# A change to a kernel

A Trainium2 kernel in raw Bass. Each change is traced through the code before it is run; then its result is given, and at the end why.

## The inputs

The reference program's inputs, by name, type and shape:

~~~text
x: float32 [4096, 128]
adj: float32 [4096, 4096]
L0_gnn_h0: float32 [4096, 128]
L0_gnn_a: float32 [256, 1]
L0_gnn_temp: float32 [5]
L0_ffn_W_in: float32 [128, 644]
L0_ffn_conv_w: float32 [384, 4]
L0_ffn_conv_b: float32 [384]
L0_ffn_dt_bias: float32 [4]
L0_ffn_A_log: float32 [4]
L0_ffn_D: float32 [4]
L0_ffn_norm_w: float32 [256]
L0_ffn_W_out: float32 [256, 128]
L0_ffn_W_lin: float32 [128, 128]
L0_ffn_b_lin: float32 [128]
~~~

## The kernel

This version passes the check below. Parts that the changes do not touch are left out, as marked.

~~~python
from contextlib import ExitStack
import numpy as np
import concourse.bass as bass
from concourse import mybir
F32 = mybir.dt.float32
F32R = mybir.dt.float32r
BF16 = mybir.dt.bfloat16
I8 = mybir.dt.int8
ALU = mybir.AluOpType
ACT = mybir.ActivationFunctionType
AX_X = mybir.AxisListType.X
P = 128
SHIFT = 30.0
THRESH = 1e-06
EPS = 1e-05
SLOPE = 0.2
def gnn_ffn_kernel(nc, x, adj, h0, a, temp, W_in, conv_w, conv_b, dt_bias, A_log, D, norm_w, W_out, W_lin, b_lin, out):
    N, F = x.shape
    NT = N // P
    IT = 4
    NG = NT // IT
    JB = 8
    NB = NT // JB
    BLOCKS = IT * NB
    JH = NT // BLOCKS
    XC = F + 2
    MASKS = 4
# ... lines 28 to 34 left out
    code_dram = nc.dram_tensor("edge_codes", (NT, P, NT * P), I8, kind="Internal").ap()
    with ExitStack() as ctx:
        def sb(name, shape, dt=F32):
            return ctx.enter_context(nc.sbuf_tensor(name, shape, dt))
        def sem(name):
# ... lines 40 to 57 stand in the diff
        a_col = sb("a_col", [P, 1])
        a2_row = sb("a2_row", [P, F])
        a1_wide = sb("a1_wide", [P, P])
        col_mean = sb("col_mean", [P, F])
# ... lines 62 to 69 left out
        colw = sb("colw", [P, 2, NT, 2])
        roww = sb("roww", [P, NT, 2])
        hcol = sb("hcol", [P, 2, NT])
        coef = sb("coef", [P, 12])
        acc_s = sb("acc_s", [P, 2, 2, XC])
        ps_sum = sb("ps_sum", [P, 2, 2, XC])
        q_c = sb("q_c", [P, 2, 2])
        k_one = sb("k_one", [P, 2, 1])
        num = sb("num", [P, XC])
        small = sb("small", [P, 24])
        row_out = sb("row_out", [P, NT, 4])
        featw = sb("featw", [P, 2, F])
# ... lines 82 to 88 stand in the diff
            if q % 3 == 0:
                return y_buffer(side)
            at = ((q - 1) * 2 + side) * JB * F
            return xnT[:, at:at + JB * F].rearrange("p (t c) -> p t c", c=F)
        class Space:
            def __init__(self, flat):
                self.flat, self.at = flat, 0
            def take(self, *shape):
                n = 1
                for d in shape:
                    n *= d
                assert self.at + n <= self.flat.shape[1], shape
                v = self.flat[:, self.at:self.at + n]
                self.at += n
                if len(shape) == 1:
                    return v
# ... lines 105 to 115 stand in the diff
        DS = (conv_w.shape[0] - DI) // 2
        TAPS = conv_w.shape[1]
        CB = conv_w.shape[0] // P
        KB = DI // P
        w_zdt = rows_space.take(DI + NH)
        w_xbc = rows_space.take(CB * P)
        w_out = rows_space.take(KB, P)
        w_outT = rows_space.take(KB, P)
        w_lin = rows_space.take(P)
        w_comb = rows_space.take(KB, P)
        conv_wt = rows_space.take(CB, TAPS)
        conv_bt = rows_space.take(CB)
        normw = rows_space.take(KB)
        b_row = rows_space.take(P)
        dt_b = rows_space.take(NH)
        a_row = rows_space.take(NH)
        d_col = rows_space.take(KB)
# ... lines 133 to 151 left out
        after = edge_space.take(P)
# ... lines 153 to 158 left out
        skip_w = adj_space.take(KB, P)
# ... lines 160 to 168 left out
        ps = [psum(f"ps{i}", [P, 512]) for i in range(4)]
        accA = [psum(f"accA{i}", [P, 512]) for i in range(2)]
        accC = [psum(f"accC{i}", [P, 512]) for i in range(2)]
        names = """x_in0 x_in1 x_in2 x_in3 small_in temp_in const_ready stats_done rstd_done norm_done norm_late dots_done xT_done xT_copied
            f1col_done sums_done negf_ready fmax_done spread_done shift_done bias_ready ycol_hi ycol_done yA_prod yA_hi yA_done yC_prod yC_hi yC_done roww_done featsum_done colw_done f1_done f1_copied ysum_done colmean_done coef_done
            a1_ready adj_in0 adj_in1 adj_in2 adj_in3 signed tr_done coded maskA_ready maskC_ready mm_done acc_read summed
            spilled scaled_done feat_done pch vch codes_in0 codes_in1 codes_in2 codes_in3 y2_prod y2_prod_pool y2_hi y2_done
            rowx_in0 rowx_in1 base_done x1_done x1b_done stored0 stored1 w_in w_ready w_turned w_copied w_mult w_done
# ... lines 177 to 183 stand in the diff
        LEAD = 2
        SLOTS = 4
# ... lines 186 to 207 left out
        points = top / 2 * (1 - np.cos(np.pi * (np.arange(64) + 0.5) / 64))
        log_c = [float(c) for c in np.polynomial.Polynomial.fit(points, series(points), 5, domain=[0, top]).convert().coef]
# ... lines 210 to 215 stand in the diff
                sp.dma_start(xn[:, k * TPC:(k + 1) * TPC, :], x_v[:, k * TPC:(k + 1) * TPC, :]).then_inc(S[f"x_in{k}"], 16)
            load_x(0)
            load_x(1)
            sp.dma_start(a2_row[:], a[F:2 * F].rearrange("f o -> o f").broadcast_to([P, F])).then_inc(S["small_in"], 16)
            sp.dma_start(a_col[:], a[0:F]).then_inc(S["small_in"], 16)
            load_x(2)
            load_x(3)
            def load_adj(G, h, wait=True):
                row = sp.snap(G) if not isinstance(G, int) else G
                if wait:
                    sp.wait_ge(S["signed"], G * BLOCKS + (h - 3))
                src = adj_v[bass.ds(row, 1), :, :, h * JH * P:(h + 1) * JH * P].rearrange("g p i j -> (g p) i j")
                sp.dma_start(adj_in[:, h % 4], src).then_inc(S[f"adj_in{h % 4}"], 16)
            def spill(G, par):
# ... lines 230 to 236 stand in the diff
            for h in range(4, BLOCKS):
                load_adj(0, h)
# ... lines 239 to 250 left out
            def load_codes(T, k):
                row = sp.snap(T) if not isinstance(T, int) else T
                if not isinstance(T, int) or T >= SLOTS:
# ... lines 254 to 267 stand in the diff
            sp.dma_start(w_xbc, W_in[:, DI:zw]).then_inc(S["w_in"], 16)
            sp.dma_start(w_out, W_out.rearrange("(k p) n -> p k n", p=P)).then_inc(S["w_in"], 16)
            sp.dma_start(w_lin, W_lin).then_inc(S["w_in"], 16)
            sp.dma_start(conv_wt, conv_w.rearrange("(k p) n -> p k n", p=P)).then_inc(S["w_in"], 16)
            sp.dma_start(conv_bt, conv_b.rearrange("(k p) -> p k", p=P), allow_slow_non_contiguous=True).then_inc(S["w_in"], 16)
            sp.dma_start(normw, norm_w.rearrange("(k p) -> p k", p=P), allow_slow_non_contiguous=True).then_inc(S["w_in"], 16)
            for dst, src, n in ((b_row, b_lin, P), (dt_b, dt_bias, NH), (a_row, A_log, NH)):
                sp.dma_start(dst, src.rearrange("(o c) -> o c", o=1).broadcast_to([P, n])).then_inc(S["w_in"], 16)
# ... lines 276 to 279 left out
            def load_rows(T, k):
                row = sp.snap(T) if not isinstance(T, int) else T
                wait(sp, "base_done", T - 1)
                sp.dma_start(x_in[:, k], xt_v[bass.ds(row, 1)].rearrange("i p j -> (i p) j")).then_inc(S[f"rowx_in{k}"], 16)
                sp.dma_start(h0_in[:, k], h0_v[bass.ds(row, 1)].rearrange("i p j -> (i p) j")).then_inc(S[f"rowx_in{k}"], 16)
            def store(T, k):
                row = sp.snap(T) if not isinstance(T, int) else T
# ... lines 287 to 292 stand in the diff
                    load_codes(s_ + (SLOTS - 1), (k + SLOTS - 1) % SLOTS)
                if then:
# ... lines 295 to 298 left out
            sp.wait_ge(S["stored0"], 8 * NT)
            sp.wait_ge(S["stored1"], 8 * NT)
        @block.gpsimd
        def _(pool):
            g = nc.gpsimd
            chain = [0]
            def link(ins):
                chain[0] += 1
                ins.then_inc(S["pch"], 1)
                pool.wait_ge(S["pch"], chain[0])
# ... lines 309 to 311 left out
            def end_chain():
                g.sem_clear(S["pch"])
                chain[0] = 0
# ... lines 315 to 336 left out
            def y_product(q, side, prod):
                if q == 1:
                    pool.wait_ge(S["f1col_done"], 1)
                if q == 2:
                    pool.wait_ge(S["f1col_done"], 2)
                if q == 3:
                    pool.wait_ge(S["yA_done" if side == 0 else "yC_done"], 1)
                g.tensor_tensor(y_first(q, side), xn[:, q * JB:(q + 1) * JB, :],
                                colw[:, side, q * JB:(q + 1) * JB, 0:1].broadcast_to([P, JB, F]), ALU.mult).then_inc(S[prod], 1)
# ... lines 346 to 393 left out
            def feature_sum(T):
                row = g.snap(T) if not isinstance(T, int) else T
                link(g.tensor_tensor(featsum[:], featsum[:], xn[:, bass.ds(row, 1), :].rearrange("p a b -> p (a b)"), ALU.add))
            link(g.memset(featsum[:], 0.0))
            pool.wait_ge(S["colmean_done"], 1)
            features(0, 0)
            features(1, 1)
# ... lines 401 to 432 stand in the diff
            for i in range(6):
                g.memset(horner[:, 1, :, i], log_c[5 - i])
            g.memset(hist[:, 0, :, 0:TAPS - 1], 0.0).then_inc(S["halo_done"], 1)
            def base_of(s_, k):
                row = g.snap(s_) if not isinstance(s_, int) else s_
# ... lines 438 to 450 left out
            def slot(s_, k, now, then, ok):
                if ok[0]:
# ... lines 453 to 455 left out
                    link(g.tensor_tensor(tiny[:, 1, 0:1], tiny[:, 0, 1:2], consts[:, 2, 0:1], ALU.add))
                    link(g.tensor_tensor(tiny[:, 1, 1:2], tiny[:, 1, 0:1], consts[:, 0, 0:1], ALU.pow))
# ... lines 458 to 463 stand in the diff
                    da = tiny[:, 2 + k % 2, NH:2 * NH]
                    link(g.tensor_tensor(da_parts[:, 0], tiny[:, 2 + k % 2, 0:NH], a_row, ALU.mult))
                    link(g.tensor_tensor(da_parts[:, 1], da, da_parts[:, 0].bitcast(F32), ALU.subtract))
# ... lines 467 to 487 left out
        def _(dve):
# ... lines 489 to 521 left out
            v.tensor_reduce(grow[:, 6:7], accA[0][:, 0:P], AX_X, ALU.max).then_inc(S["shift_done"], 1)
            dve.wait_ge(S["shift_done"], 1)
            dve.wait_ge(S["fmax_done"], 1)
            v.tensor_scalar(grow[:, 7:8], grow[:, 6:7], -1.0, SHIFT, ALU.mult, ALU.add)
            v.tensor_scalar(grow[:, 8:9], grow[:, 6:7], SLOPE - 1.0, None, ALU.mult)
# ... lines 527 to 559 stand in the diff
                wait(dve, "mm_done", n - (MASKS - 1))
                v.tensor_scalar(maskC[:, b % MASKS], src, 2.0, None, ALU.is_equal).then_inc(S["maskC_ready"], 1)
            def mask1(G, par, b):
                if b >= BLOCKS:
# ... lines 564 to 570 stand in the diff
                dve.wait_ge(S["acc_read"], T + 1)
                wait(dve, "scaled_done", T - 1)
                both = accC[k][:, 0:2 * XC].rearrange("p (a b) -> p a b", a=2)
                v.tensor_scalar(q_c[:, k], both[:, :, F + 1], w, w, ALU.mult, ALU.mult)
                v.scalar_tensor_tensor(out=ps_sum[:, k], in0=both, scalar=w, in1=acc_s[:, k], op0=ALU.mult, op1=ALU.add).then_inc(S["summed"], 1)
            def feat1(T, k):
                row = v.snap(T) if not isinstance(T, int) else T
                mine = xn[:, bass.ds(row, 1), :].rearrange("p a b -> p (a b)")
                wait(dve, "feat_done", T)
                dve.wait_ge(S["scaled_done"], T + 1)
                link(v.scalar_tensor_tensor(out=fwork[:, 0], in0=mine, scalar=k_one[:, k], in1=scaled[:, k], op0=ALU.mult, op1=ALU.add))
                link(v.tensor_scalar(fwork[:, 1], fwork[:, 0], -THRESH, THRESH, ALU.max, ALU.min))
                v.tensor_tensor(mine, fwork[:, 0], fwork[:, 1], ALU.subtract).then_inc(S["feat_done"], 1)
                end_chain()
            def supertile(G, par, first=False, last=False):
                for b in range(BLOCKS):
                    it, ch = b // NB, b % NB
                    if not (last and b + LEAD >= BLOCKS):
                        mask1(G, par, b + LEAD)
                    if not last:
                        if b == 0:
                            wait(dve, "maskA_ready", G * BLOCKS)
                            wait(dve, "spilled", G * 16)
                        if first and b == 0:
                            dve.wait_ge(S["f1_copied"], 8)
                            dve.wait_ge(S["yC_done"], NB)
                            dve.wait_ge(S["yA_done"], NB)
                        for j in range(JH):
                            codes(G + 1, 1 - par, b * JH + j)
                    if ch == 2 and not (first and it < 1):
                        sum1(G * IT + (it - 1), (it - 1) % 2)
                    if ch == 2 and not (first and it < 2):
                        feat1(G * IT + (it - 2), it % 2)
            chain = [0]
            def step(ins):
                chain[0] += 1
                ins.then_inc(S["vch"], 1)
                return chain[0]
            def link(ins):
                dve.wait_ge(S["vch"], step(ins))
            def end_chain():
                if chain[0]:
                    dve.wait_ge(S["vch"], chain[0])
                    v.sem_clear(S["vch"])
                chain[0] = 0
# ... lines 616 to 635 left out
            v.tensor_scalar(col_mean[:], accC[1][:, 0:F], 1.0 / N, None, ALU.mult).then_inc(S["colmean_done"], 1)
            supertile(0, 0, first=True)
# ... lines 638 to 670 stand in the diff
                def mask(j):
                    if (now and not (isinstance(s_, int) and s_ == 0) if j + LEAD < NB else then):
                        mask2(s_ * NB + (j + LEAD), (k + (j + LEAD) // NB) % SLOTS, j + LEAD)
# ... lines 674 to 681 left out
                if ok[0]:
                    T = s_ - 1
                    row = v.snap(T) if not isinstance(T, int) else T
# ... lines 685 to 698 left out
                if ok[0]:
                    dve.wait_ge(S["vch"], halves)
                    wait(dve, "x1b_done", T - 1)
                    v.scalar_tensor_tensor(out=x1[:, kt], in0=part[:, 0], scalar=row_out[:, bass.ds(row, 1), 0:1].rearrange("p a b -> p (a b)"), in1=base[:, kt],
                                           op0=ALU.mult, op1=ALU.add).then_inc(S["x1_done"], 1)
                mask(1)
                if ok[4]:
                    dve.wait_ge(S["rs_ready"], s_ - 4)
# ... lines 707 to 718 stand in the diff
                if ok[1]:
                    dve.wait_ge(S["in_read"], s_ - 1)
# ... lines 721 to 725 left out
                    def conv_step(i):
# ... lines 727 to 729 left out
                        ins = v.scalar_tensor_tensor(out=conv[:, cb], in0=hist[:, k2, cb, tap:tap + P], scalar=conv_wt[:, cb, tap:tap + 1],
# ... lines 731 to 752 left out
                if ok[1]:
# ... lines 754 to 773 left out
                    last = step(v.tensor_tensor_scan(horner[:, 2].rearrange("p h c -> p (h c)"), horner[:, 0].rearrange("p h c -> p (h c)"),
# ... lines 775 to 777 left out
                    last = step(v.tensor_tensor(p, horner[:, 2, :, 5], si, ALU.mult))
# ... lines 779 to 782 left out
                    last = step(v.scalar_tensor_tensor(out=tiny[:, 2 + k2, 0:NH], in0=tiny[:, 8, 0:NH], scalar=0.0, in1=p, op0=ALU.max, op1=ALU.add))
# ... lines 784 to 795 left out
                if ok[1]:
                    dve.wait_ge(S["zt_ready"], s_ - 1)
                    wait(dve, "yg_ready", s_ - 3)
                    v.scalar_tensor_tensor(out=gate[:, k2], in0=ztan, scalar=1.0, in1=zdt[:, 0:DI], op0=ALU.add, op1=ALU.mult).then_inc(S["gate_done"], 1)
                    dve.wait_ge(S["ctan_ready"], s_ - 1)
                    wait(dve, "p_y", s_ - 3)
# ... lines 802 to 807 stand in the diff
        def _(act):
            s = nc.scalar
            s.preload_act_table_set("exp_and_others")
            def sign(G, h, first=False):
                n = G * BLOCKS + h
                act.wait_ge(S[f"adj_in{h % 4}"], (G * 4 + (h // 4 + 1)) * 16)
# ... lines 814 to 841 left out
            s.activation(colw[:, 1, :, 0], f2col[:], ACT.Exp, bias=grow[:, 5:6], scale=SLOPE).then_inc(S["colw_done"], 1)
            act.wait_ge(S["colw_done"], 2)
            s.copy(Y[:, :, :, 0, F:XC], colw[:].rearrange("p s t c -> p t s c")).then_inc(S["ycol_hi"], 1)
# ... lines 845 to 855 stand in the diff
            def mask1(G, par, b):
                if b >= BLOCKS:
# ... lines 858 to 864 stand in the diff
                if round_two:
                    wait(act, "x1_done", T - 1)
                else:
                    wait(act, "scaled_done", T - 1)
                w = roww[:, bass.ds(row, 1), 0:1].rearrange("p a b -> p (a b)")
                src = accA[k][:, 0:2 * cols].rearrange("p (a b) -> p a b", a=2)
                s.mul(acc_s[:, k, :, 0:cols], src, w).then_inc(S["acc_read"], 1)
            def supertile(G, par, first=False, last=False):
                for b in range(BLOCKS):
                    it, ch = b // NB, b % NB
                    if not (last and b + LEAD >= BLOCKS):
                        mask1(G, par, b + LEAD)
                    if not last:
                        sign(G + 1, b)
                    if ch == 1 and not (first and it == 0):
                        read_acc(G * IT + (it - 1), (it - 1) % 2, XC)
            for q in range(NB):
# ... lines 882 to 906 left out
                if q == 1:
                    act.wait_ge(S["roww_done"], 1)
                    s.activation(roww[:, :, 0], hcol[:, 0], ACT.Exp, bias=-SHIFT, scale=-1.0)
                    s.activation(roww[:, :, 1], hcol[:, 1], ACT.Exp, scale=-1.0).then_inc(S["roww_done"], 1)
            supertile(0, 0, first=True)
# ... lines 912 to 933 stand in the diff
                        mask2(s_ * NB + (j + LEAD), (k + (j + LEAD) // NB) % SLOTS, j + LEAD)
                if ok[0]:
                    read_acc(s_ - 1, (k - 1) % 2, F, 1)
                if ok[2]:
                    act.wait_ge(S["conv_ready"], s_ - 2)
                    wait(act, "p_y", s_ - 4)
                    s.copy(cT[0:DS, (k - 3) % 2], xbc[DS:P, (k - 3) % 2, CB - 1]).then_inc(S["cT_ready"], 1)
# ... lines 941 to 945 left out
                if ok[1]:
# ... lines 947 to 954 left out
                    for cb in range(CB):
                        m = s.activation(conv[:, cb], ps[3][:, cb * P:(cb + 1) * P], ACT.Identity, bias=conv_bt[:, cb:cb + 1],
                                         scale=conv_wt[:, cb, TAPS - 1:TAPS])
# ... lines 958 to 977 left out
                if ok[2]:
# ... lines 979 to 986 left out
                    for h in range(NH):
                        s.activation(xdt[:, h * HD:(h + 1) * HD], ps[2][:, P + h * HD:P + (h + 1) * HD], ACT.Copy,
                                     scale=tiny[:, 2 + kc, h:h + 1]).then_inc(S["xl_ready"], 1)
# ... lines 990 to 992 left out
                    for h in range(NH):
                        last = s.activation(xdtd[:, h * HD:(h + 1) * HD], xdt[:, h * HD:(h + 1) * HD], ACT.Copy, scale=expD[:, h, P - 1:P])
                    last.then_inc(S["xdt_ready"], 1)
                if ok[3]:
                    act.wait_ge(S["p_yT"], s_ - 3)
                    wait(act, "p_o", s_ - 4)
                    s.copy(yT, ps[3][:, 0:DI].rearrange("p (c w) -> p c w", c=KB)).then_inc(S["yT_ready"], 1)
                    wait(act, "rs_ready", s_ - 4)
                    act.wait_ge(S["yg_ready"], s_ - 3)
# ... lines 1002 to 1007 stand in the diff
            t_ = nc.tensor
            def turn(G, b, first=False):
                pe.wait_ge(S["signed"], G * BLOCKS + b + 1)
                for j in range(JH):
                    jt = b * JH + j
                    if not (first and jt < TRB):
                        pe.wait_ge(S["coded"], G * NT + (jt - TRB + 1))
# ... lines 1015 to 1059 left out
            def products(n, k, b, ch, cols, y=None, between=None):
                pe.wait_ge(S["maskA_ready"], n + 1)
                if y == 1:
# ... lines 1063 to 1072 stand in the diff
                pe.wait_ge(S["maskC_ready"], n + 1)
                if y == 1:
                    pe.wait_ge(S["roww_done"], 1)
# ... lines 1076 to 1082 stand in the diff
                for b in range(BLOCKS):
                    it, ch = b // NB, b % NB
                    if first and b < LEAD:
                        turn(G + 1, b)
                        continue
                    if first and b == NB:
                        pe.wait_ge(S["colmean_done"], 1)
                    if ch == 0 and not (first and it < 2):
                        free_acc(G * IT + (it - 2))
                    products(G * BLOCKS + b, it % 2, b, ch, XC, 1 if first and it == 0 else None)
                    if not last:
                        turn(G + 1, b)
# ... lines 1095 to 1112 left out
            def turn_weights():
# ... lines 1114 to 1116 left out
                m.then_inc(S["w_turned"], 1)
            def join_weights():
                pe.wait_ge(S["w_copied"], 1)
                for kb in range(KB):
                    m = t_.matmul(ps[2][:, kb * P:(kb + 1) * P], w_outT[:, kb], w_lin, start=True, stop=True)
# ... lines 1122 to 1128 stand in the diff
                        if ch == 0:
                            wait(pe, "acc_read", s_ + (NT - 1))
                            if isinstance(s_, int) and s_ < 2:
                                pe.wait_ge(S["summed"], s_ + (NT - 1))
# ... lines 1133 to 1143 stand in the diff
                if ok[1]:
                    pe.wait_ge(S["xn2_ready"], s_ - 1)
                    if ok[4]:
                        pe.wait_ge(S["y_read"], s_ - 4)
                    t_.transpose(ps[0][:, 0:P], xn2[:, c], ident[:]).then_inc(S["p_xT"], 1)
                block(0)
                if ok[1]:
                    pe.wait_ge(S["xT_ready"], s_ - 1)
                    if ok[3]:
                        pe.wait_ge(S["exp_done"], s_ - 3)
# ... lines 1154 to 1159 stand in the diff
                    m.then_inc(S["p_in"], 1)
                if ok[3]:
                    pe.wait_ge(S["mix_ready"], s_ - 3)
# ... lines 1163 to 1229 left out
    for i, (shape, dtype) in enumerate(_OUTS):
# ... lines 1231 to 1235 left out
~~~

## The check

Each version is built for the chip and then run in the instruction-level simulator with its race detector on. The run must end, and the outputs must be finite and agree with the reference within bounds. A version can fail by a data race, a semaphore race, a deadlock, NaN or inf, wrong values, a read of memory that it has not written, or a refusal by the build. The simulator fills memory that was never written with NaN and refuses most reads of bytes that still belong to an earlier tile.

## Change 1, to the kernel above

~~~diff
--- before.py
+++ after.py
@@ -40,18 +40,27 @@
             return ctx.enter_context(nc.semaphore(name))
         def psum(name, shape, dt=F32):
             return ctx.enter_context(nc.psum_tensor(name, shape, dt))
-        adj_in = sb("adj_in", [P, 4, IT, JH * P])
-        with nc.sbuf_tensor("edges", [P, 4, IT, 2 * P], BF16) as edges:
-            pass
-        edge_room = sb("edge_room", [P, 4 * IT * P], F32R)
-        code = sb("code", [P, 2, IT, NT * P], I8)
+        def shared(name, shape, dt, then):
+            with nc.sbuf_tensor(name, shape, dt) as first:
+                pass
+            return first, *(sb(*t) for t in then)
+        adj_in, Y2_0 = shared("adj_in", [P, 4, IT, JH * P], F32, [("Y2_0", [P, JB, 2, 2, F], F32R)])
+        edges, Y2_2a = shared("edges", [P, 4, IT, 2 * P], BF16, [("Y2_2a", [P, JB, 2, F], F32R)])
+        code0 = sb("code0", [P, IT, NT * P], I8)
+        code1, Y2_3 = shared("code1", [P, IT, NT * P], I8, [("Y2_3", [P, JB, 2, 2, F], F32R)])
+        code = [code0, code1]
         maskA = sb("maskA", [P, MASKS, JB * P], F32R)
         maskC = sb("maskC", [P, MASKS, JB * P], F32R)
-        Y = sb("Y", [P, NT, 2, 2, XC], F32R)
-        f1_rows = sb("f1_rows", [P, N])
+        ROOM_R = 2 * 4 * P + 2 * P
+        Y, room, room_r = shared("Y", [P, NT, 2, 2, XC], F32R, [("room", [P, NT * 4 * XC - ROOM_R], F32), ("room_r", [P, ROOM_R], F32R)])
+        f1_rows, Y2_1 = shared("f1_rows", [P, N], F32, [("Y2_1", [P, JB, 2, 2, F], F32R)])
         xn = sb("xn", [P, NT, F])
-        xnT = code[:, 1, :, :].rearrange("p i j -> p (i j)").bitcast(F32)
-        ywork = sb("ywork", [P, 2 * JB * F])
+        xnT = code1[:, :, :].rearrange("p i j -> p (i j)").bitcast(F32)
+        ywork, Y2_2b = shared("ywork", [P, 2 * JB * F], F32, [("Y2_2b", [P, JB, 2, F], F32R)])
+        def y2_of(t, side):
+            if t // JB == 2:
+                return (Y2_2b if side else Y2_2a)[:, t % JB]
+            return (Y2_0, Y2_1, None, Y2_3)[t // JB][:, t % JB, side]
         ident = sb("ident", [P, P])
         ident2 = sb("ident2", [P, P], BF16)
         ones = sb("ones", [P, P])
@@ -82,7 +91,7 @@
         featsum = sb("featsum", [P, F])
         scaled = sb("scaled", [P, 2, F])
         fwork = sb("fwork", [P, 2, F])
-        f2_prod = code[:, 0, :, :].rearrange("p i j -> p (i j)").bitcast(F32).rearrange("p (t f) -> p t f", f=F)
+        f2_prod = code0[:, :, :].rearrange("p i j -> p (i j)").bitcast(F32).rearrange("p (t f) -> p t f", f=F)
         def y_buffer(side):
             return ywork[:, side * JB * F:(side + 1) * JB * F].rearrange("p (t c) -> p t c", c=F)
         def y_first(q, side):
@@ -105,11 +114,9 @@
                 names = "abcd"[:len(shape)]
                 sizes = {names[i]: shape[i] for i in range(len(shape) - 1)}
                 return v.rearrange(f"p ({' '.join(names)}) -> p {' '.join(names)}", **sizes)
-        rows_space = Space(f1_rows[:, :])
-        adj_space = Space(adj_in[:, :, :, :].rearrange("p a b c -> p (a b c)"))
-        code_space = Space(code[:, 1, :, :].rearrange("p i j -> p (i j)").bitcast(F32))
-        y_space = Space(ywork[:, :])
-        edge_space = Space(edge_room[:, :])
+        rows_space = Space(room[:, :])
+        adj_space = code_space = y_space = rows_space
+        edge_space = Space(room_r[:, :])
         DI = W_out.shape[0]
         NH = dt_bias.shape[0]
         HD = DI // NH
@@ -177,7 +184,7 @@
             ln_done rstd2 xn2_ready p_xT p_in p_cum p_g p_s p_y p_yT p_o xT_ready xl_ready in_read
             zt_ready nv_ready ew_ready dt_ready dam_ready conv_pre ctan_ready conv_ready halo_done gate_done
             mix_ready xdt_ready  ps_ready y_read yg_ready st_done skip_ready yT_ready ssq_ready rs_ready
-            exp_done out_done zcopy cT_ready bl_ready""".split()
+            exp_done out_done zcopy cT_ready bl_ready last_feat w_joined""".split()
         S = {n: sem(n) for n in names}
         block = ctx.enter_context(nc.Block())
         R1 = NG * BLOCKS
@@ -210,6 +217,7 @@
         def f1_bank(c):
             return accC[0] if c % 2 else accC[1]
         SPILL_AT = 8
+        Y2_AT = [[0, 1], [2, 3], [], [4, 5], [6, 7], [8, 9], [], [10, 11], [12, 13], [14, 15], [], [16, 17], [18, 19], [20, 21], [22], [23, 24, 25], [26, 27, 28, 29]]
         @block.sync
         def _(sp):
             def load_x(k):
@@ -230,7 +238,7 @@
                 row = sp.snap(G * IT) if not isinstance(G, int) else G * IT
                 sp.wait_ge(S["coded"], (G + 1) * NT)
                 dst = code_dram[bass.ds(row, IT)].rearrange("i p j -> p i j")
-                sp.dma_start(dst, code[:, par]).then_inc(S["spilled"], 16)
+                sp.dma_start(dst, code[par][:]).then_inc(S["spilled"], 16)
             for h in range(4):
                 load_adj(0, h, wait=False)
             sp.dma_start(grow[:, 0:5], temp.rearrange("(o c) -> o c", o=1).broadcast_to([P, 5])).then_inc(S["temp_in"], 16)
@@ -254,14 +262,14 @@
                     taken = sp.snap((T - SLOTS + 1) * NB + R1) if not isinstance(T, int) else (T - SLOTS + 1) * NB + R1
                     sp.wait_ge(S["maskA_ready"], taken)
                     sp.wait_ge(S["maskC_ready"], taken)
-                sp.dma_start(code[:, 0, k, :], code_dram[bass.ds(row, 1)].rearrange("i p j -> (i p) j")).then_inc(S[f"codes_in{k}"], 16)
+                sp.dma_start(code0[:, k, :], code_dram[bass.ds(row, 1)].rearrange("i p j -> (i p) j")).then_inc(S[f"codes_in{k}"], 16)
             sp.wait_ge(S["spilled"], 16 * (NG - 1))
             sp.wait_ge(S["maskA_ready"], R1 - BLOCKS)
             sp.wait_ge(S["maskC_ready"], R1 - BLOCKS)
             for T in range(SLOTS - 1):
                 load_codes(T, T)
             spill(NG - 1, 1)
-            sp.wait_ge(S["coded"], NG * NT)
+            sp.wait_ge(S["mm_done"], R1 - NB + 1)
             zw = DI + CB * P
             sp.dma_start(w_zdt[:, 0:DI], W_in[:, 0:DI]).then_inc(S["w_in"], 16)
             sp.dma_start(w_zdt[:, DI:DI + NH], W_in[:, zw:zw + NH]).then_inc(S["w_in"], 16)
@@ -287,6 +295,7 @@
                 sp.wait_ge(S["out_done"], T + 1)
                 sp.dma_start(out_v[bass.ds(row, 1)].rearrange("i p j -> (i p) j"), outb[:, k]).then_inc(S[f"stored{k}"], 16)
             sp.wait_ge(S["spilled"], 16 * NG)
+            sp.wait_ge(S["mm_done"], R1)
             load_rows(0, 0)
             def slot(s_, k, now, then, ok):
                 if not isinstance(s_, int) or s_ + SLOTS - 1 < NT:
@@ -401,32 +410,25 @@
             with g.Fori(1, NT // 2 - 1) as u:
                 for k in range(2):
                     features(u * 2 + k, k)
-            pool.wait_ge(S["mm_done"], R1 - NB + 1)
-            pool.wait_ge(S["feat_done"], JB)
-            g.tensor_tensor(y_buffer(1), xn[:, 0:JB, :], colw[:, 1, 0:JB, 0:1].broadcast_to([P, JB, F]), ALU.mult).then_inc(S["y2_prod_pool"], 1)
             features(NT - 2, 0)
-            features(NT - 1, 1)
-            pool.wait_ge(S["feat_done"], NT)
-            feature_sum(NT - 2)
-            feature_sum(NT - 1)
+            pool.wait_ge(S["feat_done"], NT - 2)
+            feature_sum(NT - 3)
             g.sem_inc(S["featsum_done"], 1)
-            def over_rows(i, j):
-                return coef[:, i:j].broadcast_to([P, NT])
-            r_all, zn_all, rho_all, kap_all = (row_out[:, :, i] for i in range(4))
-            link(g.tensor_tensor(kap_all, rho_all, over_rows(1, 2), ALU.mult))
-            link(g.tensor_tensor(kap_all, kap_all, over_rows(8, 9), ALU.add))
-            link(g.tensor_tensor(rho_all, kap_all, over_rows(10, 11), ALU.mult))
-            link(g.tensor_tensor(rho_all, rho_all, over_rows(1, 2), ALU.add))
-            link(g.tensor_tensor(r_all, r_all, rho_all, ALU.mult))
-            link(g.tensor_tensor(zn_all, r_all, zn_all, ALU.mult))
+            def base_scalars(t0, t1):
+                def over_rows(i, j):
+                    return coef[:, i:j].broadcast_to([P, t1 - t0])
+                r_all, zn_all, rho_all, kap_all = (row_out[:, t0:t1, i] for i in range(4))
+                link(g.tensor_tensor(kap_all, rho_all, over_rows(1, 2), ALU.mult))
+                link(g.tensor_tensor(kap_all, kap_all, over_rows(8, 9), ALU.add))
+                link(g.tensor_tensor(rho_all, kap_all, over_rows(10, 11), ALU.mult))
+                link(g.tensor_tensor(rho_all, rho_all, over_rows(1, 2), ALU.add))
+                link(g.tensor_tensor(r_all, r_all, rho_all, ALU.mult))
+                link(g.tensor_tensor(zn_all, r_all, zn_all, ALU.mult))
+            base_scalars(0, NT - 1)
             end_chain()
-            pool.wait_ge(S["coded"], NG * NT)
-            pool.wait_ge(S["signed"], NG * BLOCKS)
+            pool.wait_ge(S["mm_done"], R1)
             g.affine_select(out=upto, in_=ones[:], compare_op=ALU.is_ge, fill=0.0, base=0, pattern=[[1, P]], channel_multiplier=-1)
             g.affine_select(out=after, in_=ones[:], compare_op=ALU.is_gt, fill=0.0, base=0, pattern=[[-1, P]], channel_multiplier=1)
-            pool.wait_ge(S["spilled"], NG * 16)
-            pool.wait_ge(S["maskA_ready"], R1)
-            pool.wait_ge(S["maskC_ready"], R1)
             g.memset(state[:], 0.0)
             g.memset(cT, 0.0)
             g.memset(horner[:, 0], 0.0)
@@ -458,6 +460,9 @@
                     g.tensor_scalar(tiny[:, 1, 2:3], tiny[:, 0, 0:1], tiny[:, 1, 1:2], -1.0, ALU.mult, ALU.mult).then_inc(S["rstd2"], 1)
                 if now:
                     base_of(s_, k)
+                if isinstance(s_, int) and s_ == 1:
+                    pool.wait_ge(S["last_feat"], 1)
+                    base_scalars(NT - 1, NT)
                 if ok[1]:
                     wait(pool, "dt_ready", s_ - 1)
                     wait(pool, "p_cum", s_ - 2)
@@ -527,33 +532,22 @@
             v.tensor_scalar(grow[:, 9:10], grow[:, 6:7], 1.0 - SLOPE, None, ALU.mult)
             v.tensor_scalar(grow[:, 5:6], grow[:, 6:7], -SLOPE, None, ALU.mult).then_inc(S["bias_ready"], 1)
             dve.wait_ge(S["negf_ready"], 1)
-            def y_product(q, side, prod, done):
-                dve.wait_ge(S["mm_done"], R1 - NB + q + 1)
-                dve.wait_ge(S["feat_done"], (q + 1) * JB)
-                if q >= 1:
-                    dve.wait_ge(S[done], 2 * q - 1 + side)
-                v.tensor_tensor(y_buffer(side), xn[:, q * JB:(q + 1) * JB, :],
-                                colw[:, side, q * JB:(q + 1) * JB, 0:1].broadcast_to([P, JB, F]), ALU.mult).then_inc(S[prod], 1)
-            def y_low(q, side):
-                dve.wait_ge(S["y2_hi"], 2 * q + side + 1)
-                v.tensor_tensor(Y[:, q * JB:(q + 1) * JB, side, 1, 0:F], y_buffer(side),
-                                Y[:, q * JB:(q + 1) * JB, side, 0, 0:F].bitcast(F32), ALU.subtract).then_inc(S["y2_done"], 1)
             def y_low_a(q):
                 dve.wait_ge(S["yA_hi"], q + 1)
                 v.tensor_tensor(Y[:, q * JB:(q + 1) * JB, 0, 1, 0:F], y_first(q, 0),
                                 Y[:, q * JB:(q + 1) * JB, 0, 0, 0:F].bitcast(F32), ALU.subtract).then_inc(S["yA_done"], 1)
-            def y_second(q):
-                y_product(q, 0, "y2_prod", "y2_done")
-                if q > 0:
-                    y_product(q, 1, "y2_prod", "y2_done")
-                y_low(q, 0)
-                y_low(q, 1)
+            def y2_low(t):
+                for side in range(2):
+                    dve.wait_ge(S["y2_hi"], 2 * t + side + 1)
+                    y = y2_of(t, side)
+                    v.scalar_tensor_tensor(out=y[:, 1], in0=xn[:, t, :], scalar=colw[:, side, t, 0:1], in1=y[:, 0].bitcast(F32),
+                                           op0=ALU.mult, op1=ALU.subtract).then_inc(S["y2_done"], 1)
             def codes(G, par, jt):
                 n = G * NT + jt
                 dve.wait_ge(S["tr_done"], n + 1)
                 rows = bass.ds(v.snap(G * 512) if not isinstance(G, int) else G * 512, 512)
                 v.scalar_tensor_tensor(
-                    out=code[:, par, :, jt * P:(jt + 1) * P], in0=f1_rows[:, rows].rearrange("p (i r) -> p i r", i=IT),
+                    out=code[par][:, :, jt * P:(jt + 1) * P], in0=f1_rows[:, rows].rearrange("p (i r) -> p i r", i=IT),
                     scalar=neg_f2[:, jt:jt + 1], in1=ps[jt % TRB][:, :].rearrange("p (i r) -> p i r", i=IT),
                     op0=ALU.is_gt, op1=ALU.add).then_inc(S["coded"], 1)
             def mask_c(n, src, b):
@@ -564,7 +558,7 @@
                     G, par, b = G + 1, 1 - par, b - BLOCKS
                 it, ch = b // NB, b % NB
                 dve.wait_ge(S["coded"], G * NT + (NT if it else (ch + 1) * JB))
-                mask_c(G * BLOCKS + b, code[:, par, it, ch * JB * P:(ch + 1) * JB * P], b)
+                mask_c(G * BLOCKS + b, code[par][:, it, ch * JB * P:(ch + 1) * JB * P], b)
             def sum1(T, k):
                 row = v.snap(T) if not isinstance(T, int) else T
                 w = roww[:, bass.ds(row, 1), 1:2].rearrange("p a b -> p (a b)")
@@ -638,33 +632,72 @@
             with v.Fori(0, NG // 2 - 1) as u:
                 supertile(u * 2 + 1, 1)
                 supertile(u * 2 + 2, 0)
-            supertile(NG - 1, 1, last=True)
             def mask2(n, k, j):
                 b = j % NB
                 dve.wait_ge(S[f"codes_in{k}"], code_count(n, k, b))
-                mask_c(n + R1, code[:, 0, k, b * JB * P:(b + 1) * JB * P], b)
-            y_second(0)
-            mask2(0, 0, 0)
-            sum1(NT - 1, 1)
-            y_second(1)
-            mask2(1, 0, 1)
+                mask_c(n + R1, code0[:, k, b * JB * P:(b + 1) * JB * P], b)
+            G = NG - 1
+            for b in range(BLOCKS):
+                it, ch = b // NB, b % NB
+                if b + LEAD < BLOCKS:
+                    mask1(G, 1, b + LEAD)
+                else:
+                    mask2(b + LEAD - BLOCKS, 0, b + LEAD - BLOCKS)
+                if ch == (1 if it == IT - 1 else 2):
+                    sum1(G * IT + (it - 1), (it - 1) % 2)
+                if ch == 2:
+                    feat1(G * IT + (it - 2), it % 2)
+                for t in Y2_AT[b]:
+                    y2_low(t)
+            for t in Y2_AT[BLOCKS]:
+                y2_low(t)
+            T = NT - 1
+            E, num_T, den_T = roww[:, T, 0:1], ps_sum[:, 1, 0, 0:F], ps_sum[:, 1, 0, F:F + 1]
+            r_T, zn_T, rho_T = (row_out[:, T, i:i + 1] for i in range(3))
+            two, q_T, s_T, qz_T, k_T = hcol[:, 0, 0:2], hcol[:, 0, 2:3], hcol[:, 0, 3:4], hcol[:, 0, 4:5], hcol[:, 0, 5:6]
+            sum1(T, 1)
+            dve.wait_ge(S["summed"], NT)
+            step(v.scalar_tensor_tensor(out=two, in0=acc_s[:, 1, :, F + 1], scalar=E, in1=q_c[:, 1], op0=ALU.mult, op1=ALU.add))
+            link(v.tensor_tensor(ps_sum[:, 1, 0], ps_sum[:, 1, 0], ps_sum[:, 1, 1], ALU.add))
+            step(v.tensor_scalar(zn_T, den_T, 0.0, float(N), ALU.is_equal, ALU.mult))
+            link(v.tensor_tensor(q_T, two[:, 0:1], two[:, 1:2], ALU.add))
+            step(v.tensor_tensor(s_T, den_T, zn_T, ALU.add))
+            link(v.tensor_tensor(qz_T, q_T, zn_T, ALU.add))
+            step(v.reciprocal(r_T, s_T))
+            link(v.scalar_tensor_tensor(out=scaled[:, 1], in0=col_mean[:], scalar=zn_T, in1=num_T, op0=ALU.mult, op1=ALU.add))
+            link(v.scalar_tensor_tensor(out=rho_T, in0=qz_T, scalar=r_T, in1=r_T, op0=ALU.mult, op1=ALU.mult))
+            link(v.tensor_scalar(rho_T, rho_T, 0.5, None, ALU.mult))
+            link(v.tensor_tensor(k_T, coef[:, 5:6], rho_T, ALU.subtract))
+            link(v.tensor_scalar(fwork[:, 1], xn[:, T, :], k_T, None, ALU.mult))
+            link(v.scalar_tensor_tensor(out=fwork[:, 0], in0=scaled[:, 1], scalar=r_T, in1=fwork[:, 1], op0=ALU.mult, op1=ALU.add))
+            link(v.tensor_scalar(fwork[:, 1], fwork[:, 0], -THRESH, THRESH, ALU.max, ALU.min))
+            v.tensor_tensor(xn[:, T, :], fwork[:, 0], fwork[:, 1], ALU.subtract).then_inc(S["last_feat"], 1)
+            end_chain()
+            mask2(2, 0, 2)
+            dve.wait_ge(S["last_feat"], 1)
             feat1(NT - 2, 0)
-            dve.wait_ge(S["w_in"], 16 * 13)
-            v.tensor_scalar(w_zdt[:, 0:DI], w_zdt[:, 0:DI], 0.5, None, ALU.mult)
-            v.tensor_scalar(conv_wt, conv_wt, 0.5, None, ALU.mult)
-            v.tensor_scalar(conv_bt, conv_bt, 0.5, None, ALU.mult).then_inc(S["w_ready"], 1)
-            dve.wait_ge(S["signed"], NG * BLOCKS)
-            for kb in range(KB):
-                v.tensor_scalar(skip_w[:, kb], ident[:], d_col[:, kb:kb + 1], None, ALU.mult).then_inc(S["skip_ready"], 1)
-            y_second(2)
-            mask2(2, 0, 2)
             mask2(3, 0, 3)
-            feat1(NT - 1, 1)
-            dve.wait_ge(S["w_turned"], 1)
-            v.tensor_copy(w_outT, ps[1][:, 0:KB * P].rearrange("p (k n) -> p k n", k=KB)).then_inc(S["w_copied"], 1)
-            y_second(3)
-            dve.wait_ge(S["w_ready"], 2)
-            v.tensor_scalar(a_row, a_row, -1.0, None, ALU.mult).then_inc(S["w_done"], 1)
+            y2_low(NT - 2)
+            y2_low(NT - 1)
+            def weights():
+                dve.wait_ge(S["w_in"], 16 * 13)
+                v.tensor_scalar(w_zdt[:, 0:DI], w_zdt[:, 0:DI], 0.5, None, ALU.mult)
+                v.tensor_scalar(conv_wt, conv_wt, 0.5, None, ALU.mult)
+                v.tensor_scalar(conv_bt, conv_bt, 0.5, None, ALU.mult).then_inc(S["w_ready"], 1)
+                for kb in range(KB):
+                    v.tensor_scalar(skip_w[:, kb], ident[:], d_col[:, kb:kb + 1], None, ALU.mult).then_inc(S["skip_ready"], 1)
+                dve.wait_ge(S["w_ready"], 2)
+                v.tensor_scalar(a_row, a_row, -1.0, None, ALU.mult).then_inc(S["w_done"], 1)
+                dve.wait_ge(S["w_turned"], 1)
+                v.tensor_copy(w_outT, ps[1][:, 0:KB * P].rearrange("p (k n) -> p k n", k=KB)).then_inc(S["w_copied"], 1)
+            def weights_joined():
+                dve.wait_ge(S["w_mult"], 1)
+                for kb in range(KB):
+                    m = v.tensor_scalar(w_comb[:, kb], ps[2][:, kb * P:(kb + 1) * P], normw[:, kb:kb + 1], float(np.sqrt(DI)), ALU.mult, ALU.mult)
+                m.then_inc(S["w_joined"], 1)
+            def second_mean():
+                dve.wait_ge(S["ysum_done"], 1)
+                v.tensor_scalar(col_mean[:], ps[3][:, 0:F], 1.0 / N, None, ALU.mult).then_inc(S["colmean_done"], 1)
             def heads(ap):
                 return ap.rearrange("p (h w) -> p h w", h=NH)
             def slot(s_, k, now, then, ok):
@@ -707,12 +740,6 @@
                     wait(dve, f"stored{1 - k2}", (s_ - 5 - (1 - k2)) * 8)
                     v.scalar_tensor_tensor(out=outb[:, 1 - k2], in0=ps[1][:, P:P + F], scalar=tiny[:, 6, 2:3], in1=x1b[:, (k - 1) % SLOTS],
                                            op0=ALU.mult, op1=ALU.add).then_inc(S["out_done"], 1)
-                if isinstance(s_, int) and s_ == 0:
-                    dve.wait_ge(S["w_mult"], 1)
-                    for kb in range(KB):
-                        v.tensor_scalar(w_comb[:, kb], ps[2][:, kb * P:(kb + 1) * P], normw[:, kb:kb + 1], float(np.sqrt(DI)), ALU.mult, ALU.mult)
-                    dve.wait_ge(S["ysum_done"], 1)
-                    v.tensor_scalar(col_mean[:], ps[3][:, 0:F], 1.0 / N, None, ALU.mult).then_inc(S["colmean_done"], 1)
                 if ok[0]:
                     dve.wait_ge(S["x1_done"], T + 1)
                     seen = step(v.bn_stats(tiny[:, 7, 0:6], x1[:, kt]))
@@ -802,6 +829,11 @@
                     wait(dve, "cT_ready", s_ - 3)
                     v.scalar_tensor_tensor(out=xbc[:, k2], in0=gate_t, scalar=1.0, in1=conv, op0=ALU.add, op1=ALU.mult).then_inc(S["conv_ready"], 1)
                 mask(3)
+                if isinstance(s_, int) and s_ == 0:
+                    weights()
+                    second_mean()
+                if isinstance(s_, int) and s_ == 1:
+                    weights_joined()
                 end_chain()
             schedule(v, slot)
         @block.scalar
@@ -845,11 +877,22 @@
             def y_high_one(q, side):
                 act.wait_ge(S["yC_prod" if side else "yA_prod"], q + 1)
                 s.copy(Y[:, q * JB:(q + 1) * JB, side, 0, 0:F], y_first(q, side)).then_inc(S["yC_hi" if side else "yA_hi"], 1)
-            def y2_high(q, prods):
+            def y2_high(t):
+                act.wait_ge(S["feat_done" if t < NT - 1 else "last_feat"], t + 1 if t < NT - 1 else 1)
+                if t == 0:
+                    act.wait_ge(S["signed"], NG * BLOCKS)
+                if t == JB:
+                    act.wait_ge(S["coded"], NG * NT)
+                if t == 2 * JB:
+                    act.wait_ge(S["tr_done"], NG * NT)
+                if t == 3 * JB:
+                    act.wait_ge(S["spilled"], NG * 16)
+                if t >= 3 * JB:
+                    used = R1 - BLOCKS + ((t - 3 * JB) // 2 + 1) * NB
+                    act.wait_ge(S["maskA_ready"], used)
+                    act.wait_ge(S["maskC_ready"], used)
                 for side in range(2):
-                    name, count = prods[side]
-                    act.wait_ge(S[name], count)
-                    s.copy(Y[:, q * JB:(q + 1) * JB, side, 0, 0:F], y_buffer(side)).then_inc(S["y2_hi"], 1)
+                    s.activation(y2_of(t, side)[:, 0], xn[:, t, :], ACT.Copy, scale=colw[:, side, t, 0:1]).then_inc(S["y2_hi"], 1)
             def mask_a(n, src, b):
                 wait(act, "mm_done", n - (MASKS - 1))
                 s.activation(maskA[:, b % MASKS], src, ACT.Relu, bias=-2.0).then_inc(S["maskA_ready"], 1)
@@ -858,7 +901,7 @@
                     G, par, b = G + 1, 1 - par, b - BLOCKS
                 it, ch = b // NB, b % NB
                 act.wait_ge(S["coded"], G * NT + (NT if it else (ch + 1) * JB))
-                mask_a(G * BLOCKS + b, code[:, par, it, ch * JB * P:(ch + 1) * JB * P], b)
+                mask_a(G * BLOCKS + b, code[par][:, it, ch * JB * P:(ch + 1) * JB * P], b)
             def read_acc(T, k, cols, round_two=0):
                 row = s.snap(T) if not isinstance(T, int) else T
                 act.wait_ge(S["mm_done"], T * NB + (NB + round_two * R1))
@@ -912,22 +955,28 @@
             with s.Fori(0, NG // 2 - 1) as u:
                 supertile(u * 2 + 1, 1)
                 supertile(u * 2 + 2, 0)
-            supertile(NG - 1, 1, last=True)
             def mask2(n, k, j):
                 b = j % NB
                 act.wait_ge(S[f"codes_in{k}"], code_count(n, k, b))
-                mask_a(n + R1, code[:, 0, k, b * JB * P:(b + 1) * JB * P], b)
-            y2_high(0, (("y2_prod", 1), ("y2_prod_pool", 1)))
-            mask2(0, 0, 0)
+                mask_a(n + R1, code0[:, k, b * JB * P:(b + 1) * JB * P], b)
+            G = NG - 1
+            for b in range(BLOCKS):
+                it, ch = b // NB, b % NB
+                if b + LEAD < BLOCKS:
+                    mask1(G, 1, b + LEAD)
+                else:
+                    mask2(b + LEAD - BLOCKS, 0, b + LEAD - BLOCKS)
+                if ch == (0 if it == IT - 1 else 1):
+                    read_acc(G * IT + (it - 1), (it - 1) % 2, XC)
+                for t in Y2_AT[b]:
+                    y2_high(t)
+            for t in Y2_AT[BLOCKS]:
+                y2_high(t)
             read_acc(NT - 1, 1, XC)
-            y2_high(1, (("y2_prod", 2), ("y2_prod", 3)))
-            mask2(1, 0, 1)
-            act.wait_ge(S["w_in"], 16 * 13)
-            s.activation(a_row, a_row, ACT.Exp).then_inc(S["w_ready"], 1)
-            y2_high(2, (("y2_prod", 4), ("y2_prod", 5)))
             mask2(2, 0, 2)
             mask2(3, 0, 3)
-            y2_high(3, (("y2_prod", 6), ("y2_prod", 7)))
+            y2_high(NT - 2)
+            y2_high(NT - 1)
             def slot(s_, k, now, then, ok):
                 def mask(j):
                     if (now and not (isinstance(s_, int) and s_ == 0) if j + LEAD < NB else then):
@@ -1002,6 +1051,9 @@
                     wait(act, "ssq_ready", s_ - 4)
                     s.activation(junk, yg, ACT.Square, accum_out=tiny[:, 6, 1:2]).then_inc(S["ssq_ready"], 1)
                 mask(3)
+                if isinstance(s_, int) and s_ == 0:
+                    act.wait_ge(S["w_in"], 16 * 13)
+                    s.activation(a_row, a_row, ACT.Exp).then_inc(S["w_ready"], 1)
             schedule(s, slot)
         @block.tensor
         def _(pe):
@@ -1063,10 +1115,10 @@
                     pe.wait_ge(S["ycol_done"], 1)
                     pe.wait_ge(S["yA_done"], ch + 1)
                 if y == 2:
-                    pe.wait_ge(S["y2_done"], 2 * ch + 2)
+                    pe.wait_ge(S["y2_done"], 2 * JB * (ch + 1))
                 for l in range(JB):
                     jt = ch * JB + l
-                    t_.matmul(accA[k][:, 0:2 * cols], maskA[:, b % MASKS, l * P:(l + 1) * P], Y[:, jt, 0, :, 0:cols],
+                    t_.matmul(accA[k][:, 0:2 * cols], maskA[:, b % MASKS, l * P:(l + 1) * P], y2_of(jt, 0) if cols == F else Y[:, jt, 0, :, 0:cols],
                               start=jt == 0, stop=jt == NT - 1)
                 if between is not None:
                     between()
@@ -1076,7 +1128,7 @@
                     pe.wait_ge(S["yC_done"], ch + 1)
                 for l in range(JB):
                     jt = ch * JB + l
-                    m = t_.matmul(accC[k][:, 0:2 * cols], maskC[:, b % MASKS, l * P:(l + 1) * P], Y[:, jt, 1, :, 0:cols],
+                    m = t_.matmul(accC[k][:, 0:2 * cols], maskC[:, b % MASKS, l * P:(l + 1) * P], y2_of(jt, 1) if cols == F else Y[:, jt, 1, :, 0:cols],
                                   start=jt == 0, stop=jt == NT - 1)
                 m.then_inc(S["mm_done"], 1)
             def supertile(G, par, first=False, last=False):
@@ -1122,7 +1174,9 @@
                 m.then_inc(S["w_mult"], 1)
             def feature_mean():
                 pe.wait_ge(S["featsum_done"], 1)
-                t_.matmul(ps[3][:, 0:F], ones[:], featsum[:], start=True, stop=True).then_inc(S["ysum_done"], 1)
+                t_.matmul(ps[3][:, 0:F], ones[:], featsum[:], start=True, stop=False)
+                t_.matmul(ps[3][:, 0:F], ones[:], xn[:, NT - 2, :], start=False, stop=False)
+                t_.matmul(ps[3][:, 0:F], ones[:], xn[:, NT - 1, :], start=False, stop=True).then_inc(S["ysum_done"], 1)
             def slot(s_, k, now, then, ok):
                 def block(ch, between=None):
                     if now:
@@ -1133,11 +1187,11 @@
                             wait(pe, "x1_done", s_ - 1)
                         early = isinstance(s_, int) and s_ == 0
                         products(s_ * NB + (R1 + ch), k % 2, ch, ch, F, 2 if early else None, between)
-                        if early and ch == 0:
+                        if early and ch == 3:
                             turn_weights()
-                        if early and ch == 2:
+                            feature_mean()
+                        if isinstance(s_, int) and s_ == 1 and ch == 2:
                             join_weights()
-                            feature_mean()
                     elif between is not None:
                         between()
                 c = k % 2
@@ -1154,6 +1208,8 @@
                         pe.wait_ge(S["bl_ready"], s_ - 3)
                     if ok[4]:
                         pe.wait_ge(S["yT_ready"], s_ - 4)
+                    if isinstance(s_, int) and s_ == 2:
+                        pe.wait_ge(S["w_joined"], 1)
                     t_.matmul(ps[2][:, 0:DI + NH], xn2T, w_zdt, start=True, stop=True)
                     for cb in range(CB):
                         m = t_.matmul(ps[3][:, cb * P:(cb + 1) * P], w_xbc[:, cb * P:(cb + 1) * P], xn2T, start=True, stop=True)
~~~

### Trace

1. The diff in order.
 - Allocation: `shared` frees a buffer and lays new ones over it. Y2_0 lies on adj_in, Y2_2a on edges, Y2_3 on code1, Y2_1 on f1_rows, Y2_2b on ywork, and `room`/`room_r` on Y. `code` becomes two tensors.
 - Spaces: rows/adj/code/y all take from `room`; edge takes from `room_r`.
 - Semaphores `last_feat` and `w_joined` are added; table `Y2_AT` is added.
 - SP: the weight loads wait on `mm_done`; `load_rows` waits `mm_done >= R1`.
 - Pool: the round-two product and `features(NT-1)` go; `base_scalars` is split; waits become `mm_done >= R1`.
 - DVE: `y2_low` per tile, last supertile inlined, tile NT-1 computed here, weights moved into slots 0 and 1.
 - ACT: `y2_high` per tile, last supertile inlined, `a_row` Exp moved to slot 0.
 - PE: `y2_of` operands, new counts, `turn_weights`/`feature_mean` after ch 3, `join_weights` in slot 1, three-matmul mean.

2. Sizes. `Y2_AT` covers t = 0..29 and NT-2, NT-1 follow, so NT = 32, NB = 4, BLOCKS = 16, NG = 8, JH = 2, R1 = 128; take F = 128.
 - adj_in is 4·4·256·4 = 16384 B; Y2_0 is 8·4·128·4 = 16384 B.
 - edges 8192 B against Y2_2a 8192 B; code1 16384 B against Y2_3 16384 B; ywork 8192 B against Y2_2b 8192 B.
 - Y is 32·520·4 = 66560 B; room 15360·4 plus room_r 1280·4 gives 66560 B.
 - The old spaces held 4096+4096+4096+2048 = 14336 floats, which fits in 15360. The edge takes beyond `after` are left out. The total does not grow.

3. Do the weight DMAs overwrite Y while PE reads it? They wait `mm_done >= R1 - NB + 1` = 125, so block 124 (it 3, ch 0) is finished; later blocks read Y tiles 8..31, floats from 8·520 = 4160. The weight takes come first in `room`. With DI = 256, NH = 4, CB = 3, TAPS = 4 (inferred from bank widths), they sum to about 1700 floats, below 4160. The increment sits on the last C matmul, and the Trainium skill's tensor page says matmuls complete in program order. Disjoint bytes close it.

4. Who else writes `room` early? `load_rows` and the Pool memsets wait 128. ACT reaches its slots after `read_acc(NT-1)`, which waits `mm_done` 31·4+4 = 128; DVE passes `acc_read >= 32` in `sum1(31)`, behind that. All ordered.

5. Is each Y2 buffer free when ACT first writes it?
 - t = 0 waits `signed` 128 (adj_in readers).
 - t = 8 waits `coded` 256 (f1_rows readers).
 - t = 16 waits `tr_done` 256 (edges read by PE); ywork was last used before the first supertile, behind `yA_done`/`yC_done`.
 - t = 24 waits `spilled` 128 and masks. One code1 row of 4096 B holds two tiles of 2048 B, so t = 24, 25 need row it = 0: used = 112+4 = 116. t = 30, 31 need 128. The formula `(t - 3*JB)//2 + 1` gives exactly that.

6. Is the y2 data ready? `y2_high(t)` waits `feat_done >= t+1`. `feat1(26)`, 27, 28, 29 run at b = 2, 6, 10, 14. At b = 15, t = 25 needs 26; at index 16, t = 29 needs 30, given at b = 14. t = 30 needs 31 from `feat1(NT-2)`; t = 31 needs `last_feat`. PE waits 16·(ch+1), ending at 64 = 2·32.

7. Can the inlined supertile deadlock?
 - At b = 14 both mask engines run `mask2(0,0,0)`, waiting `mm_done` 128-3 = 125. Block 124 needs mask 12 and tile 29 read, whose `sum1` was at b = 10.
 - ACT's `read_acc(30)` at b = 12 waits 124, block 123, whose masks were issued at b = 9. DVE's `sum1(30)` at b = 13 waits `acc_read` 31.
 - spill(7) waits only `coded` 256 after three code loads that need masks at 112. `spilled` 128 therefore arrives.
 - The last masks wait 127 and 128 with no dependence on round two. No cycle appears.

8. Tile 31 on DVE. `sum1(31)` then `summed >= 32`. Each consumer follows a `link` covering its producers: `q_T` waits count 4, covering `zn_T` at 3; `rho_T` follows the link covering `r_T`; fwork[:,1] is read after its link. The VectorE page warns that DRAIN alone does not protect a same-engine read; these links carry the semaphore. scaled[:,1] was last read by `feat1(29)` at b = 14 on DVE. hcol[:,0] was read by ACT for `roww`, long before. For an empty row, zn = N, s = N, qz = N, giving 1/N before the halving: consistent. `features` itself is left out, so the stored form of rho (halved) cannot be compared line by line.

9. featsum. The old tail summed NT-2 and NT-1 after `features(NT-1)`, so `features(T)` sums T-2; the new last one sums 28. `feature_sum(NT-3)` adds 29 after `feat_done` 30. PE adds tiles 30 and 31, after `y2_done` 64. Every tile enters once.

10. Does dropping `features(31)` leave a wait short? `sum1(31)` and `read_acc(31)` wait `scaled_done` 30; `feat1(30)` waits 31, given by `features(30)`. PE slots 0 and 1 wait `summed` 31 and 32, both incremented. Round-two `read_acc(0)` overwrites acc_s[:,0]: Pool's reading of tile 30 precedes `scaled_done` 31, then `feat_done` 31, which ACT awaited in `y2_high(30)`.

11. row_out of tile 31: DVE writes before `last_feat`; Pool waits it in slot 1 before `base_scalars(31,32)`. base_of for tile 31 comes at slot 31 on the same queue.

12. Weights. PE turns into ps[1] and sums into ps[3] after block 3 of slot 0. DVE ends slot 0 with `weights()`, waiting `w_ready` 2 (ACT, end of its slot 0) and `w_turned`. Of PE, ACT's slot 0 needs only `mm_done` 129 and 130; it also waits for `codes_in1` and `w_in`. `join_weights` at slot 1 waits `w_copied`; ps[2] is next written at slot 2 behind `w_joined`. ps[3] is read by `second_mean`, earlier on DVE than `w_joined`, so slot 2's matmul into it is ordered too. ACT's conv_wt read follows `p_in`.

13. Legality: `ACT.Copy` with a [P,1] scale writes F32R in SBUF; DVE subtracts the bitcast; matmul takes [P,2,128], 256 columns, within a bank.

14. Weighing. No fault follows from the printed lines. The riskiest new access is the weight DMA into Y under running matmuls, closed by the `mm_done` 125 wait and the 4160-float bound. Left-out readers of `rho` and `colmean_done` keep some doubt. The forecast is a pass.

Verdict before the run: it passes the check (chance of passing: 77 in 100).

### Result

The version passed the check. It also gave the right result on a Trainium2 chip.

## Why change 1 passed

A near version failed with a data race:

~~~text
PsumBankConflict: PSUM bank conflict (core 0): PE WRITE(ps2) and the earlier DVE READ(ps2) both use PSUM bank 2, partitions 0-31, and nothing orders them: the earlier instruction is DVE instruction #796 and engine PE is only synchronized with DVE instructions through #793.
Prior Instruction I-3198 : DVE TensorScalarPtr out=[dt.float32@room_set+1412:[[15360, 128], [1, 128]]] in=[dt.float32@ps2_set+128:[[512, 128], [1, 128]], dt.float32@room_set+1556:[[15360, 128], [1, 1]], 16] op0=AluOpType.mult reverse0=False op1=AluOpType.mult reverse1=False apply_transpose=False is_tensor_scalar_addr=False is_scalar_tensor_tensor=False is_tensor_tensor_scan=False negate_second_output=False 
[cut]
~~~

From that version to this one:

~~~diff
--- before.py
+++ after.py
@@ -185,5 +185,5 @@
             zt_ready nv_ready ew_ready dt_ready dam_ready conv_pre ctan_ready conv_ready halo_done gate_done
             mix_ready xdt_ready  ps_ready y_read yg_ready st_done skip_ready yT_ready ssq_ready rs_ready
-            exp_done out_done zcopy cT_ready bl_ready last_feat""".split()
+            exp_done out_done zcopy cT_ready bl_ready last_feat w_joined""".split()
         S = {n: sem(n) for n in names}
         block = ctx.enter_context(nc.Block())
@@ -694,5 +694,6 @@
                 dve.wait_ge(S["w_mult"], 1)
                 for kb in range(KB):
-                    v.tensor_scalar(w_comb[:, kb], ps[2][:, kb * P:(kb + 1) * P], normw[:, kb:kb + 1], float(np.sqrt(DI)), ALU.mult, ALU.mult)
+                    m = v.tensor_scalar(w_comb[:, kb], ps[2][:, kb * P:(kb + 1) * P], normw[:, kb:kb + 1], float(np.sqrt(DI)), ALU.mult, ALU.mult)
+                m.then_inc(S["w_joined"], 1)
             def second_mean():
                 dve.wait_ge(S["ysum_done"], 1)
@@ -1208,4 +1209,6 @@
                     if ok[4]:
                         pe.wait_ge(S["yT_ready"], s_ - 4)
+                    if isinstance(s_, int) and s_ == 2:
+                        pe.wait_ge(S["w_joined"], 1)
                     t_.matmul(ps[2][:, 0:DI + NH], xn2T, w_zdt, start=True, stop=True)
                     for cb in range(CB):
~~~

The easiest place to break is `ps[2]`. `join_weights` now writes it in PE's slot 1. DVE reads it in `weights_joined()` at the very end of its slot 1, and PE overwrites it with `t_.matmul(ps[2][:, 0:DI + NH], xn2T, w_zdt, start=True, stop=True)`. What holds is `m.then_inc(S["w_joined"], 1)` on the last `w_comb` read, with `pe.wait_ge(S["w_joined"], 1)` at `s_ == 2`.

The near version lacked exactly that name, increment and wait. Its message names a PE write and DVE #796, a read at `ps2_set+128`, with PE synchronized with DVE only through #793. The offset 128 makes #796 the `kb = 1` multiply: output 1412 is the `w_comb` base 1284 plus 128. So the waits already in PE's slot 2 stopped short of that read.

In the kernel before the change the same multiply stood in DVE's slot 0, ahead of later DVE work for which PE waits: the masks of tile 2, made from DVE's slot 1 on, raise the `maskC_ready` count that `block(0)` of PE's slot 2 awaits before the matmul into `ps[2]`.

The deciding rule comes from the message: conflicting engines on a PSUM bank must be ordered. The Trainium skill's PSUM page agrees, calling a TensorE write against a VectorE read on one bank and quadrant a `PSUM_COLLISION`. The near version on a chip: not run.

The trace in hindsight. The forecast was right. 

Step 12 decided it: it placed the `join_weights` write, the DVE read and the next write at slot 2 "behind `w_joined`". Step 14 nevertheless named the weight DMA into Y as the riskiest access; the near run points to `ps[2]` instead.

The message confirms step 3's inferred shapes: base 1284 gives NH = 4, and `normw` at 1555 fits CB = 3 and TAPS = 4.

Step 9 guessed that `features(T)` sums T-2, step 8 could not see the stored form of rho, and step 10 took Pool's read of `acc_s` from left-out lines. The pass and the right result on the chip speak for the last two; the guess of step 9 they leave open.

To carry over. When a PSUM read is moved to a later point on its engine, check that the next matmul into that bank and quadrant is still ordered behind that read, for example by a semaphore raised by that read or by a later compute instruction of the same engine, since the old waits may now cover only instructions ahead of it.
